# A change to a kernel

A Trainium2 kernel in raw Bass. Each change is traced through the code before it is run; then its result is given, and at the end why.

## The inputs

From the reference program:

~~~python
kernel_name = 'mk_macaron_d1_jaxref_r4_82e7c3'
_drawn_inputs = setup_inputs
def setup_inputs(seed: int=0):
    np.random.seed(seed)
    _w = jnp.asarray
    def _L0_attn_setup():
        import jax, jax.numpy as jnp
        import numpy as np
        B, L, E, H = (1, 1024, 256, 16)
        D = E // H
        EPS = 1e-06
        key = jax.random.key(seed)
        k1, k2, k3 = jax.random.split(key, 3)
        x = jax.random.normal(k1, (B, L, E), dtype=jnp.float32)
        qkv_w = jax.random.normal(k2, (E, 3 * E), dtype=jnp.float32) / np.sqrt(E)
        qkv_b = jnp.zeros((3 * E,), dtype=jnp.float32)
        out_w = jax.random.normal(k3, (E, E), dtype=jnp.float32) / np.sqrt(E)
        out_b = jnp.zeros((E,), dtype=jnp.float32)
        return {'x': x, 'qkv_w': qkv_w, 'qkv_b': qkv_b, 'out_w': out_w, 'out_b': out_b}
    _L0_attn_in = _L0_attn_setup()
    def _L0_ffn_setup():
        import jax, jax.numpy as jnp
        import numpy as np
        DIM = 256
        HIDDEN = 768
        SCALE = 1.0 / 127.0
        def _dequant(w_int, dtype):
            return w_int.astype(dtype) * jnp.asarray(SCALE, dtype)
        key = jax.random.key(seed)
        k_x, k_g, k_u, k_d = jax.random.split(key, 4)
        x = jax.random.normal(k_x, (4, 512, DIM), dtype=jnp.float32)
        w_gate = jax.random.randint(k_g, (HIDDEN, DIM), -127, 128, dtype=jnp.int32)
        w_up = jax.random.randint(k_u, (HIDDEN, DIM), -127, 128, dtype=jnp.int32)
        w_down = jax.random.randint(k_d, (DIM, HIDDEN), -127, 128, dtype=jnp.int32)
        return {'x': x, 'w_gate': w_gate, 'w_up': w_up, 'w_down': w_down}
    _L0_ffn_in = _L0_ffn_setup()
    _d = {'L0_attn_x': _L0_attn_in['x'], 'L0_attn_qkv_w': _L0_attn_in['qkv_w'], 'L0_attn_qkv_b': _L0_attn_in['qkv_b'], 'L0_attn_out_w': _L0_attn_in['out_w'], 'L0_attn_out_b': _L0_attn_in['out_b'], 'L0_ffn_w_gate': _L0_ffn_in['w_gate'], 'L0_ffn_w_up': _L0_ffn_in['w_up'], 'L0_ffn_w_down': _L0_ffn_in['w_down']}
    _x0 = _d['L0_attn_x']
    _d['L0_attn_x'] = jax.random.normal(jax.random.fold_in(jax.random.key(seed), 1), (8, 1024, 256), dtype=_x0.dtype)
    del _x0
    return _d
def setup_inputs(seed=0):
    import zlib
    import numpy as np
    out = dict(_drawn_inputs(seed))
    spreads = {'L0_attn_qkv_b': (0.0, 2.0), 'L0_attn_out_b': (0.0, 2.0)}
    factors = {'L0_attn_qkv_w': 24.792, 'L0_attn_out_w': 8.0}
    for name, (base, spread) in spreads.items():
        noise = np.random.default_rng([zlib.crc32(name.encode()), seed]).standard_normal(out[name].shape)
        drawn = base * np.exp(spread * noise) if base else spread * noise
        out[name] = jnp.asarray(drawn.astype(out[name].dtype))
    for name, factor in factors.items():
        out[name] = (out[name] * factor).astype(out[name].dtype)
    return out
~~~

## The kernel

This version passes the check below. Parts that the changes do not touch are left out, as marked.

~~~python
from contextlib import ExitStack
import concourse.bass as bass
from concourse import mybir
FP32 = mybir.dt.float32
FP16 = mybir.dt.float16
I32 = mybir.dt.int32
ALU = mybir.AluOpType
ACT = mybir.ActivationFunctionType
AX = mybir.AxisListType
P = 128
B, L, E, H = 8, 1024, 256, 16
D = E // H
F = 768
HALF = L // 2
T = HALF // P
KE = E // P
KF = F // P
LN_EPS = 1e-5
DEN_EPS = 1e-6
W_SCALE = 1.0 / 127.0
XN_UP = 1024.0
H_UP = 0.5
W_UP = 1024.0
O_UP = 4.0
LIMITS = ((128.0, 0.0), (128.0, 0.0), (128.0, 0.0), (16.0, 2.0 ** -6), (16.0, 2.0 ** -6), (4096.0, 0.0))
NL = len(LIMITS)
BIG = 0
TR = 4
DOWN = 6
NUM = 6
STATE = 7
LAG = 2
NS = 2 * KF
N_LN = 6
N_GU = 4 * KF
N_DN = 8
N_CH = 2 * T
N_PROJ = 8
N_VP = 4
def build(nc, x, w_gate, w_up, w_down, w_qkv, b_cols, b_v, w_out, b_out, out):
    x_t = x.rearrange("b (h t p) e -> b h p t e", h=2, p=P)
    out_t = out.rearrange("b (h t p) e -> b h p t e", h=2, p=P)
    with ExitStack() as ctx:
        def sb(name, shape, dt=FP32):
            return ctx.enter_context(nc.sbuf_tensor(name, shape, dt))
        def sem(name):
            return ctx.enter_context(nc.semaphore(name))
        ps = ctx.enter_context(nc.psum_tensor("ps", [P, 8, 512], FP32))
        wg = sb("wg", [P, KE, F])
        wu = sb("wu", [P, KE, F])
        wd = sb("wd", [P, KF, E])
        wqkv = sb("wqkv", [P, KE, 3 * E])
        wo = sb("wo", [P, KE, E])
        bqk = sb("bqk", [P, 4])
        minus_bqk = sb("minus_bqk", [P, 4])
        bv_row = sb("bv_row", [1, E])
        bo_row = sb("bo_row", [1, E])
        bv = sb("bv", [P, E])
        bo = sb("bo", [P, E])
        ident = sb("ident", [P, P])
        ident16 = sb("ident16", [P, P], FP16)
        causal = sb("causal", [P, P])
        same_head = sb("same_head", [P, P])
        parity = sb("parity", [P, 2])
        ones = sb("ones", [P, HALF])
        minus_half = sb("minus_half", [P, T])
        den_eps = sb("den_eps", [P, 1])
        wg16 = sb("wg16", [P, KE, F], FP16)
        wu16 = sb("wu16", [P, KE, F], FP16)
        wd16 = sb("wd16", [P, KF, E], FP16)
# ... lines 71 to 100 left out
        elu_m = sb("elu_m", [P, 2, HALF])
# ... lines 102 to 123 left out
        ffn_w_ready = sem("ffn_w_ready")
        consts_ready = sem("consts_ready")
        setup_steps = sem("setup_steps")
        bias_rows_done = sem("bias_rows_done")
        bias_ready = sem("bias_ready")
        limits_ready = sem("limits_ready")
        absmax_ready = sem("absmax_ready")
        check_steps = sem("check_steps")
        branch_ready = sem("branch_ready")
        att_hi_done = sem("att_hi_done")
        ffn_w16_ready = sem("ffn_w16_ready")
        split_ready = sem("split_ready")
        x_loaded = [sem("x_loaded_a"), sem("x_loaded_b")]
        x_stored = [sem("x_stored_a"), sem("x_stored_b")]
        stats_done = sem("stats_done")
        sums_done = sem("sums_done")
        mean_done = sem("mean_done")
        var_ready = sem("var_ready")
        rstd_ready = sem("rstd_ready")
        xn_ready = sem("xn_ready")
# ... lines 144 to 153 left out
        o_hi_done = sem("o_hi_done")
        o_lo_done = sem("o_lo_done")
        dn_done = sem("dn_done")
        res_done = sem("res_done")
        xb_done = sem("xb_done")
        vp_done = sem("vp_done")
        v_done = sem("v_done")
        proj_done = sem("proj_done")
        relu_done = sem("relu_done")
        elu_done = sem("elu_done")
        kq_done = sem("kq_done")
        kt_done = sem("kt_done")
        ktok_done = sem("ktok_done")
        qz_done = sem("qz_done")
        kcum_done = sem("kcum_done")
        z_done = sem("z_done")
        den_done = sem("den_done")
        den_copied = sem("den_copied")
        rden_done = sem("rden_done")
# ... lines 173 to 181 left out
        def either(eng, program):
            eng.wait_ge(branch_ready, 1)
            split = eng.value_load(use_split[0:1, 0:1], min_val=0, max_val=1)
            with eng.If(split == 0):
                program(False)
            with eng.Else():
                program(True)
        def v_heads(t, f):
            return v_tok[:, t, f * 8:f * 8 + 8, 0:D]
        def v_padded(t, h):
            flat = v_tok[:, t].rearrange("p h d -> p (h d)")
            at = 2 * D * h - D * (h % 2)
            return flat[:, at:at + 2 * D]
        @block.sync
        def _(sp):
            def load_ffn(i, dst, src):
                sp.dma_start(dst[:, :, :].bitcast(I32),
                             src.rearrange("(k p) n -> p k n", p=P)).then_inc(ffn_w_loaded[i], 16)
            sp.dma_start(xin[:, 0], x_t[0, 0]).then_inc(x_loaded[0], 16)
            load_ffn(0, wg, w_gate)
            sp.dma_start(bqk[:, :], b_cols).then_inc(biases_loaded, 16)
            sp.dma_start(bv_row[:, :], b_v).then_inc(biases_loaded, 16)
            sp.dma_start(bo_row[:, :], b_out).then_inc(biases_loaded, 16)
# ... lines 205 to 224 left out
        def _(pool):
# ... lines 226 to 236 left out
            nc.gpsimd.affine_select(out=heads, in_=heads, compare_op=ALU.is_ge, fill=0.0,
                                    base=0, pattern=[[-D, P // D], [0, D]], channel_multiplier=1).then_inc(consts_ready, 1)
            pool.wait_ge(consts_ready, 2)
            nc.gpsimd.affine_select(out=heads, in_=heads, compare_op=ALU.is_ge, fill=0.0,
                                    base=D - 1, pattern=[[D, P // D], [0, D]], channel_multiplier=-1).then_inc(consts_ready, 1)
            def pow_rstd(at):
                pool.wait_ge(var_ready, at)
                nc.gpsimd.tensor_tensor(rstd[:, :], var_eps[:, :], minus_half[:, :], ALU.pow).then_inc(rstd_ready, 1)
            def add_b_out(b, h):
                pool.wait_ge(res_done, b * N_DN + (2 * h + 2 + 2))
                nc.gpsimd.tensor_tensor(xb[:, h], xr[:, h], bo[:, :].unsqueeze(1).broadcast_to([P, T, E]),
                                        ALU.add).then_inc(xb_done, 1)
            def attention_in(b, h):
                for f in range(KE):
                    pool.wait_ge(kq_done, b * N_PROJ + (4 * h + f + 1 + 2))
                    for v in range(2):
                        last = nc.gpsimd.tensor_tensor(qz[:, f, v, :], qT[:, f, :],
                                                       parity[:, v:v + 1].broadcast_to([P, HALF]), ALU.mult)
                    last.then_inc(qz_done, 1)
                for f in range(KE):
                    pool.wait_ge(kcum_done, b * 4 + (2 * h + f + 1))
                    nc.gpsimd.tensor_tensor(z[:, f, :], qT[:, f, :], kcum[:, h, f, :], ALU.mult).then_inc(z_done, 1)
            def lo_of_h(split, b, ffn, tiles):
                if split:
                    for s in tiles:
                        pool.wait_ge(h_hi_done, b * N_GU + (NS * ffn + s + 1))
                        nc.gpsimd.tensor_tensor(hT16[:, s // KF, s % KF, 1, :], h32[:, s % 2, :],
                                                hT16[:, s // KF, s % KF, 0, :], ALU.subtract).then_inc(h_lo_done, 1)
            def lo_of_o(split, b, h, chunks):
                if split:
                    for c in chunks:
                        tok = slice(c * P, c * P + P)
                        pool.wait_ge(o_hi_done, b * N_CH + (T * h + c + 1))
                        nc.gpsimd.tensor_tensor(oT16[:, :, 1, tok], o32[:, :, tok], oT16[:, :, 0, tok],
                                                ALU.subtract).then_inc(o_lo_done, 1)
            def program(split):
                with pool.Fori(0, B) as b:
                    ln = b * N_LN
                    lo_of_h(split, b, 0, range(1))
                    pow_rstd(ln + 2)
                    lo_of_h(split, b, 0, range(1, 8))
                    pow_rstd(ln + 3)
                    lo_of_h(split, b, 0, range(8, NS))
                    attention_in(b, 0)
                    pow_rstd(ln + 4)
                    add_b_out(b, 0)
                    lo_of_o(split, b, 0, range(1))
                    add_b_out(b, 1)
                    lo_of_o(split, b, 0, range(1, T))
                    attention_in(b, 1)
                    pow_rstd(ln + 5)
                    lo_of_o(split, b, 1, range(T))
                    lo_of_h(split, b, 1, range(2))
                    pow_rstd(ln + 6)
                    lo_of_h(split, b, 1, range(2, 5))
                    pow_rstd(ln + 7)
                    lo_of_h(split, b, 1, range(5, NS))
            pow_rstd(1)
            for i, (w, w16) in enumerate(((wg, wg16), (wu, wu16), (wd, wd16))):
                pool.wait_ge(ffn_w_ready, i + 1)
                nc.gpsimd.tensor_scalar(w16[:, :, :], w[:, :, :], LIMITS[i][0], -LIMITS[i][0], ALU.min,
                                        ALU.max).then_inc(ffn_w16_ready, 1)
            pool.wait_ge(limits_ready, 1)
            nc.gpsimd.partition_all_reduce(absmax_all[:, :], absmax[:, :], P,
                                           bass.bass_isa.ReduceOp.max).then_inc(absmax_ready, 1)
            either(pool, program)
        @block.scalar
        def _(act):
            def copy_xt(split, h, at):
                act.wait_ge(xt_done, at)
                if split:
                    nc.scalar.activation(xT16[:, h, :, 0, :], tr16[:, 0], ACT.Copy).then_inc(xt_copied, 1)
                else:
                    nc.scalar.activation(xT[:, h], ps[:, TR:TR + KE, :], ACT.Copy).then_inc(xt_copied, 1)
            def hi_of_xn(split, at):
                if split:
                    act.wait_ge(xn_ready, at)
                    nc.scalar.activation(xn16[:, :, 0, :], xn[:, :, :], ACT.Copy).then_inc(xn_hi_done, 1)
            def hi_of_h(split, b, ffn, s):
                if split:
                    act.wait_ge(h_done, b * N_GU + (NS * ffn + s + 1 + 2))
                    nc.scalar.activation(hT16[:, s // KF, s % KF, 0, :], h32[:, s % 2, :],
                                         ACT.Copy).then_inc(h_hi_done, 1)
            def gate(split, b, ffn, tiles, xn_at=None, copy=None):
                c_gate = W_SCALE / XN_UP
                for s in tiles:
                    n = NS * ffn + s
                    act.wait_ge(gu_done, b * N_GU + (n + 1))
                    act.wait_ge(h_done, b * N_GU + (n - 1 + 2))
                    nc.scalar.activation(silu[:, s % 2, :], ps[:, BIG + 2 * (s % 2), :], ACT.Silu,
                                         scale=c_gate).then_inc(silu_done, 1)
                    if s == tiles[-1] and xn_at is not None:
                        hi_of_xn(split, xn_at)
                    if s == tiles[-1] and copy is not None:
                        copy_xt(split, *copy)
                    hi_of_h(split, b, ffn, s)
            def attention(split, b, h, next_h, next_ln):
                c_att = 1.0 / (XN_UP * (W_UP if split else 1.0))
                for j in range(4):
                    bias = bqk[:, j:j + 1]
                    minus_bias = minus_bqk[:, j:j + 1]
                    act.wait_ge(proj_done, b * N_PROJ + (4 * h + j + 1))
                    act.wait_ge(kq_done, b * N_PROJ + (4 * h + j - 1 + 2))
                    nc.scalar.activation(elu_m[:, j % 2, :], ps[:, BIG + j, :], ACT.Relu, bias=minus_bias,
                                         scale=-c_att).then_inc(relu_done, 1)
                    nc.scalar.activation(elu_r[:, j % 2, :], ps[:, BIG + j, :], ACT.Relu, bias=bias, scale=c_att)
                    act.wait_ge(relu_done, b * N_PROJ + (4 * h + j + 1))
                    nc.scalar.activation(elu_e[:, j % 2, :], elu_m[:, j % 2, :], ACT.Exp,
                                         scale=-1.0).then_inc(elu_done, 1)
                for i in range(2):
                    act.wait_ge(kt_done, b * N_VP + (2 * h + i + 1))
                    nc.scalar.activation(k_tok[:, 2 * i:2 * i + 2, :],
                                         ps[:, TR + i, :].rearrange("p (t e) -> p t e", t=2),
                                         ACT.Copy).then_inc(ktok_done, 1)
                act.wait_ge(den_done, b * 2 + (h + 1))
                nc.scalar.activation(den[:, :, :], ps[:, TR:TR + KE, :], ACT.Identity,
                                     bias=den_eps[:, 0:1]).then_inc(den_copied, 1)
                hi_of_xn(split, next_ln)
                for c in range(T):
                    if c == 2:
                        copy_xt(split, next_h, next_ln)
                    if split:
                        tok = slice(c * P, c * P + P)
                        act.wait_ge(o_done, b * N_CH + (T * h + c + 1))
                        nc.scalar.activation(oT16[:, :, 0, tok], o32[:, :, tok], ACT.Copy).then_inc(o_hi_done, 1)
            def program(split):
                copy_xt(split, 0, 1)
                if split:
                    for w, w16 in ((wqkv, wqkv16), (wo, wo16)):
                        nc.scalar.activation(w16[:, :, 0, :], w[:, :, :], ACT.Copy, scale=W_UP).then_inc(att_hi_done, 1)
                with act.Fori(0, B) as b:
                    ln = b * N_LN
                    gate(split, b, 0, range(3), xn_at=ln + 2)
                    gate(split, b, 0, range(3, 5))
                    copy_xt(split, 1, ln + 2)
                    gate(split, b, 0, range(5, 10), xn_at=ln + 3)
                    gate(split, b, 0, range(10, NS), copy=(0, ln + 3))
                    nc.scalar.activation(spare_exp[:, 0:1], den_eps[:, 0:1], ACT.Exp)
                    attention(split, b, 0, 1, ln + 4)
                    attention(split, b, 1, 0, ln + 5)
                    gate(split, b, 1, range(4), xn_at=ln + 6)
                    gate(split, b, 1, range(4, 6), copy=(1, ln + 6))
                    gate(split, b, 1, range(6, 9), xn_at=ln + 7)
                    gate(split, b, 1, range(9, NS))
                    copy_xt(split, 0, ln + 7)
            def float32_of(i, w):
                act.wait_ge(ffn_w_loaded[i], 16)
                nc.scalar.activation(w[:, :, :], w[:, :, :].bitcast(I32), ACT.Copy).then_inc(ffn_w_ready, 1)
            float32_of(0, wg)
            float32_of(1, wu)
            hi_of_xn(True, 1)
            float32_of(2, wd)
            either(act, program)
        @block.vector
        def _(dve):
            def lo_of_attention_weights():
                for i, (w, w16) in enumerate(((wqkv, wqkv16), (wo, wo16))):
                    dve.wait_ge(att_hi_done, i + 1)
                    last = nc.vector.scalar_tensor_tensor(out=w16[:, :, 1, :], in0=w[:, :, :], scalar=W_UP,
                                                          in1=w16[:, :, 0, :], op0=ALU.mult, op1=ALU.subtract)
                last.then_inc(split_ready, 1)
            def ln_stats(src, at, load=None):
                up = XN_UP
                if load is not None:
                    dve.wait_ge(*load)
                for t in range(T):
                    last = nc.vector.bn_stats(stats[:, t, :], src[:, t, :])
                last.then_inc(stats_done, 1)
                dve.wait_ge(stats_done, at)
                mean_e, dev_e, mean_o, dev_o = (stats[:, :, i] for i in (1, 2, 4, 5))
                nc.vector.tensor_tensor(mean2[:, :], mean_e, mean_o, ALU.add)
                nc.vector.tensor_tensor(gap[:, :], mean_e, mean_o, ALU.subtract)
                nc.vector.scalar_tensor_tensor(out=dev[:, :], in0=dev_e, scalar=E * LN_EPS, in1=dev_o,
                                               op0=ALU.add, op1=ALU.add).then_inc(sums_done, 1)
                dve.wait_ge(sums_done, at)
                nc.vector.tensor_scalar(mean[:, :], mean2[:, :], 0.5, None, ALU.mult)
                nc.vector.scalar_tensor_tensor(out=gap2[:, :], in0=gap[:, :], scalar=0.25 / (up * up), in1=gap[:, :],
                                               op0=ALU.mult, op1=ALU.mult).then_inc(mean_done, 1)
                dve.wait_ge(mean_done, at)
                nc.vector.scalar_tensor_tensor(out=var_eps[:, :], in0=dev[:, :], scalar=1.0 / (E * up * up), in1=gap2[:, :],
                                               op0=ALU.mult, op1=ALU.add).then_inc(var_ready, 1)
            def ln_apply(src, at, before=None):
                dve.wait_ge(rstd_ready, at)
                if before is not None:
                    dve.wait_ge(xt_done, before)
                for t in range(T):
                    last = nc.vector.tensor_scalar(xn[:, t, :], src[:, t, :], mean[:, t:t + 1],
                                                   rstd[:, t:t + 1], ALU.subtract, ALU.mult)
                last.then_inc(xn_ready, 1)
            def lo_of_xn(split, at):
                if split:
                    dve.wait_ge(xn_hi_done, at)
                    nc.vector.tensor_tensor(xn16[:, :, 1, :], xn[:, :, :], xn16[:, :, 0, :],
                                            ALU.subtract).then_inc(xn_lo_done, 1)
            def lo_of_xt(split, h, at):
                if split:
                    dve.wait_ge(xt_done, at)
                    nc.vector.tensor_copy(xT16[:, h, :, 1, :], tr16[:, 1]).then_inc(xt_lo_done, 1)
            def gate_times_up(split, b, ffn, tiles):
                c_up = W_SCALE * (H_UP if split else 1.0) / XN_UP
                for s in tiles:
                    n = NS * ffn + s
                    dve.wait_ge(silu_done, b * N_GU + (n + 1))
                    if split:
                        dve.wait_ge(h_lo_done, b * N_GU + (n - 1 + 2))
                    nc.vector.scalar_tensor_tensor(out=h32[:, s % 2, :] if split else hT[:, s // KF, s % KF, :],
                                                   in0=ps[:, BIG + 2 * (s % 2) + 1, :],
                                                   scalar=c_up, in1=silu[:, s % 2, :],
                                                   op0=ALU.mult, op1=ALU.mult).then_inc(h_done, 1)
            def residual(split, b, ffn, h):
                c_down = 0.5 * W_SCALE / (H_UP if split else 1.0)
                if ffn == 0:
                    dve.wait_ge(x_stored[h], b * 16 + 16)
                for i in range(2):
                    src = (xr if ffn else xin)[:, h, 2 * i:2 * i + 2, :]
                    dve.wait_ge(dn_done, b * N_DN + (4 * ffn + 2 * h + i + 1))
                    nc.vector.scalar_tensor_tensor(out=xr[:, h, 2 * i:2 * i + 2, :],
                                                   in0=ps[:, DOWN + i, :].rearrange("p (t e) -> p t e", t=2),
                                                   scalar=c_down, in1=src,
                                                   op0=ALU.mult, op1=ALU.add).then_inc(res_done, 1)
            def q_or_k(b, h, tiles):
                for j in tiles:
                    dst = (qT, kT)[j // 2][:, j % 2, :]
                    dve.wait_ge(elu_done, b * N_PROJ + (4 * h + j + 1))
                    nc.vector.tensor_tensor(dst, elu_e[:, j % 2, :], elu_r[:, j % 2, :], ALU.add).then_inc(kq_done, 1)
            def v_bank(split, b, h, i):
                c_att = 1.0 / (XN_UP * (W_UP if split else 1.0))
                dve.wait_ge(vp_done, b * N_VP + (2 * h + i + 1))
                for t in (2 * i, 2 * i + 1):
                    last = nc.vector.scalar_tensor_tensor(
                        out=v_tok[:, t, :, 0:D],
                        in0=ps[:, TR + i, (t % 2) * E:(t % 2) * E + E].rearrange("p (h d) -> p h d", d=D),
                        scalar=c_att, in1=bv[:, :].rearrange("p (h d) -> p h d", d=D),
                        op0=ALU.mult, op1=ALU.add)
                last.then_inc(v_done, 1)
            def k_and_v(split, b, h):
                q_or_k(b, h, range(2, 3))
                v_bank(split, b, h, 0)
                q_or_k(b, h, range(3, 4))
                v_bank(split, b, h, 1)
            def scan(b, h):
                for f in range(KE):
                    dve.wait_ge(kq_done, b * N_PROJ + (4 * h + 2 + f + 1 + 2))
                    if h:
                        dve.wait_ge(kcum_done, b * 4 + (f + 1))
                    nc.vector.tensor_tensor_scan(kcum[:, h, f, :], ones[:, :], kT[:, f, :],
                                                 kcum[:, 0, f, HALF - 1:HALF] if h else 0.0,
                                                 ALU.mult, ALU.add).then_inc(kcum_done, 1)
            def attention_chunks(split, b, h, ln, next_h):
                o = o32 if split else oT
                for c in range(T):
                    n = T * h + c
                    for i in range(2):
                        dve.wait_ge(s_done, b * 2 * N_CH + (2 * n + i + 1))
                        nc.vector.tensor_tensor(
                            scores[:, 2 * i:2 * i + 2].rearrange("p g f v q -> p (g f v) q"),
                            ps[:, BIG + 2 * i:BIG + 2 * i + 2, :].rearrange("p g (x q) -> p (g x) q", q=P),
                            causal[:, :].unsqueeze(1).broadcast_to([P, 8, P]), ALU.mult).then_inc(masked, 1)
                    if n < N_CH - 1:
                        dve.wait_ge(ku_done, b * (N_CH - 1) + (n + 1))
                        nc.vector.tensor_tensor(state[:, :, :],
                                                ps[:, STATE, 0:KE * P].rearrange("p (f e) -> p f e", f=KE),
                                                same_head[:, :].unsqueeze(1).broadcast_to([P, KE, P]),
                                                ALU.mult).then_inc(state_done, 1)
                    tok = slice(c * P, c * P + P)
                    if c == 0:
                        ln_apply(xr[:, next_h], ln, ln - 1)
                        dve.wait_ge(den_copied, b * 2 + (h + 1))
                    if c == 1:
                        lo_of_xn(split, ln)
                    if c == 2:
                        lo_of_xt(split, next_h, ln)
                    nc.vector.reciprocal(rden[:, :, tok], den[:, :, tok]).then_inc(rden_done, 1)
                    dve.wait_ge(rden_done, b * N_CH + (n + 1))
                    dve.wait_ge(pv_done, b * N_CH + (n + 1))
                    nc.vector.scalar_tensor_tensor(out=o[:, :, tok],
                                                   in0=ps[:, NUM, 0:KE * P].rearrange("p (f q) -> p f q", f=KE),
                                                   scalar=O_UP if split else 1.0, in1=rden[:, :, tok],
                                                   op0=ALU.mult, op1=ALU.mult).then_inc(o_done, 1)
                if h:
                    nc.vector.memset(state[:, :, :], 0.0).then_inc(state_done, 1)
            def attention_residual(split, b, h):
                c_op = 1.0 / (O_UP * W_UP) if split else 1.0
                dve.wait_ge(xb_done, b * 2 + (h + 1))
                for i in range(2):
                    dve.wait_ge(op_done, b * N_VP + (2 * h + i + 1))
                    nc.vector.scalar_tensor_tensor(out=xr[:, h, 2 * i:2 * i + 2, :],
                                                   in0=ps[:, TR + i, :].rearrange("p (t e) -> p t e", t=2),
                                                   scalar=c_op, in1=xb[:, h, 2 * i:2 * i + 2, :],
                                                   op0=ALU.mult, op1=ALU.add).then_inc(res2_done, 1)
            def own_residual(b, ffn, h):
                dve.wait_ge(res_done, b * N_DN + (4 * ffn + 2 * h + 2 + 2))
            nc.vector.memset(ones[:, :], 1.0).then_inc(setup_steps, 1)
            nc.vector.memset(state[:, :, :], 0.0).then_inc(state_done, 1)
# ... lines 531 to 544 left out
            def largest(i, w):
                return nc.vector.tensor_reduce(absmax[:, i:i + 1], w, AX.XY if i < NL - 1 else AX.X, ALU.max,
                                               apply_absolute_value=True)
            dve.wait_ge(ffn_w_ready, 1)
            largest(0, wg[:, :, :])
            dve.wait_ge(biases_loaded, 16 * 3)
            nc.vector.tensor_scalar(minus_bqk[:, :], bqk[:, :], -1.0, None, ALU.mult)
            dve.wait_ge(bias_rows_done, 1)
            nc.vector.tensor_copy(bv[:, :], ps[:, TR, 0:E])
            nc.vector.tensor_copy(bo[:, :], ps[:, TR, E:2 * E]).then_inc(bias_ready, 1)
            ln_apply(xin[:, 0], 1)
            dve.wait_ge(ffn_w_ready, 2)
            largest(1, wu[:, :, :])
            lo_of_xn(True, 1)
            dve.wait_ge(bias_ready, 1)
            largest(NL - 1, bv[:, :])
            dve.wait_ge(ffn_w_ready, 3)
            largest(2, wd[:, :, :])
            dve.wait_ge(att_w_loaded[0], 16)
            largest(3, wqkv[:, :, :])
            dve.wait_ge(att_w_loaded[1], 16)
            last = largest(4, wo[:, :, :])
            last.then_inc(limits_ready, 1)
            dve.wait_ge(absmax_ready, 1)
            nc.vector.tensor_tensor(below[:, :], absmax_all[0:1, :], upper[:, :], ALU.is_le)
            nc.vector.tensor_tensor(above[:, :], absmax_all[0:1, :], lower[:, :], ALU.is_ge).then_inc(check_steps, 1)
            dve.wait_ge(check_steps, 1)
            nc.vector.tensor_tensor(within[:, :], below[:, :], above[:, :], ALU.mult).then_inc(check_steps, 1)
            dve.wait_ge(check_steps, 2)
            nc.vector.tensor_reduce(all_within[:, :], within[:, :], AX.X, ALU.min).then_inc(check_steps, 1)
            dve.wait_ge(check_steps, 3)
            nc.vector.tensor_copy(use_split[:, :], all_within[:, :]).then_inc(branch_ready, 1)
            def program(split):
                lo_of_xt(split, 0, 1)
                if split:
                    lo_of_attention_weights()
                with dve.Fori(0, B) as b:
                    ln = b * N_LN
                    gate_times_up(split, b, 0, range(1))
                    ln_stats(xin[:, 1], ln + 2, (x_loaded[1], b * 16 + 16))
                    gate_times_up(split, b, 0, range(1, 2))
                    ln_apply(xin[:, 1], ln + 2, ln + 1)
                    gate_times_up(split, b, 0, range(2, 3))
                    lo_of_xn(split, ln + 2)
                    gate_times_up(split, b, 0, range(3, 5))
                    lo_of_xt(split, 1, ln + 2)
                    gate_times_up(split, b, 0, range(5, 8))
                    residual(split, b, 0, 0)
                    own_residual(b, 0, 0)
                    ln_stats(xr[:, 0], ln + 3)
                    gate_times_up(split, b, 0, range(8, 9))
                    ln_apply(xr[:, 0], ln + 3, ln + 2)
                    gate_times_up(split, b, 0, range(9, 10))
                    lo_of_xn(split, ln + 3)
                    gate_times_up(split, b, 0, range(10, NS))
                    lo_of_xt(split, 0, ln + 3)
                    q_or_k(b, 0, range(2))
                    residual(split, b, 0, 1)
                    k_and_v(split, b, 0)
                    scan(b, 0)
                    own_residual(b, 0, 1)
                    ln_stats(xr[:, 1], ln + 4)
                    attention_chunks(split, b, 0, ln + 4, 1)
                    q_or_k(b, 1, range(2))
                    attention_residual(split, b, 0)
                    k_and_v(split, b, 1)
                    scan(b, 1)
                    dve.wait_ge(res2_done, b * 4 + 2)
                    ln_stats(xr[:, 0], ln + 5)
                    attention_chunks(split, b, 1, ln + 5, 0)
                    gate_times_up(split, b, 1, range(2))
                    attention_residual(split, b, 1)
                    dve.wait_ge(res2_done, b * 4 + 4)
                    ln_stats(xr[:, 1], ln + 6)
                    gate_times_up(split, b, 1, range(2, 3))
                    ln_apply(xr[:, 1], ln + 6, ln + 5)
                    gate_times_up(split, b, 1, range(3, 4))
                    lo_of_xn(split, ln + 6)
                    gate_times_up(split, b, 1, range(4, 6))
                    lo_of_xt(split, 1, ln + 6)
                    ln_stats(xin[:, 0], ln + 7, (x_loaded[0], b * 16 + 32))
                    gate_times_up(split, b, 1, range(6, 7))
                    ln_apply(xin[:, 0], ln + 7, ln + 6)
                    gate_times_up(split, b, 1, range(7, 8))
                    residual(split, b, 1, 0)
                    gate_times_up(split, b, 1, range(8, 9))
                    lo_of_xn(split, ln + 7)
                    gate_times_up(split, b, 1, range(9, NS))
                    lo_of_xt(split, 0, ln + 7)
                    residual(split, b, 1, 1)
            either(dve, program)
        @block.tensor
        def _(pe):
            HI, LO = 0, 1
            def product(dst, terms):
                for i, (stationary, moving) in enumerate(terms):
                    last = nc.tensor.matmul(dst, stationary, moving, start=(i == 0), stop=(i == len(terms) - 1))
                return last
            def transpose_xn(split, at):
                if split:
                    pe.wait_ge(xn_lo_done, at)
                    for r in (HI, LO):
                        for f in range(KE):
                            for t in range(T):
                                last = nc.tensor.transpose(tr16[:, r, f, t * P:t * P + P],
                                                           xn16[:, t, r, f * P:f * P + P], ident16[:, :])
                else:
                    pe.wait_ge(xn_ready, at)
                    for f in range(KE):
                        for t in range(T):
                            last = nc.tensor.transpose(ps[:, TR + f, t * P:t * P + P],
                                                       xn[:, t, f * P:f * P + P], ident[:, :])
                last.then_inc(xt_done, 1)
            def wait_xt(split, at):
                pe.wait_ge(xt_copied, at)
                if split:
                    pe.wait_ge(xt_lo_done, at)
            def gate_up(split, b, ffn, s):
                h, m = divmod(s, KF)
                pe.wait_ge(h_done, b * N_GU + (NS * ffn + s - 1 + 2))
                cols = slice(m * P, m * P + P)
                for j in range(2):
                    if split:
                        w = (wg16, wu16)[j]
                        terms = [(w[:, k, cols], xT16[:, h, k, r, :]) for k in range(KE) for r in (HI, LO)]
                    else:
                        w = (wg, wu)[j]
                        terms = [(w[:, k, cols], xT[:, h, k, :]) for k in range(KE)]
                    last = product(ps[:, BIG + 2 * (s % 2) + j, :], terms)
                last.then_inc(gu_done, 1)
            def down(split, b, ffn, s):
                h, k = divmod(s, KF)
                pe.wait_ge(h_lo_done if split else h_done, b * N_GU + (NS * ffn + s + 1 + 2))
                for i in range(2):
                    if k == 0:
                        pe.wait_ge(res_done, b * N_DN + (4 * ffn + 2 * h + i - 1 + 2))
                    for t in (2 * i, 2 * i + 1):
                        tok = slice(t * P, t * P + P)
                        dst = ps[:, DOWN + i, (t % 2) * E:(t % 2) * E + E]
                        parts = [hT16[:, h, k, r, tok] for r in (HI, LO)] if split else [hT[:, h, k, tok]]
                        for r, part in enumerate(parts):
                            last = nc.tensor.matmul(dst, part, (wd16 if split else wd)[:, k, :],
                                                    start=(k == 0 and r == 0 and t % 2 == 0), stop=(k == KF - 1),
                                                    skip_group_check=True)
                    if k == KF - 1:
                        last.then_inc(dn_done, 1)
            pairs = ((HI, HI), (HI, LO), (LO, HI))
            def q_or_k(split, h, j):
                col = j * P
                if split:
                    terms = [(wqkv16[:, k, s, col:col + P], xT16[:, h, k, r, :])
                             for k in range(KE) for s, r in pairs]
                else:
                    terms = [(wqkv[:, k, col:col + P], xT[:, h, k, :]) for k in range(KE)]
                product(ps[:, BIG + j, :], terms).then_inc(proj_done, 1)
            def q_or_k_after_ffn(split, b):
                for j in range(4):
                    if j % 2 == 0:
                        pe.wait_ge(h_done, b * N_GU + (NS - LAG + j // 2 + 1 + 2))
                    q_or_k(split, 0, j)
                    if j == 0:
                        down(split, b, 0, NS - 1)
            def v_and_k(split, b, h):
                for i in range(2):
# ... lines 709 to 716 left out
                    last.then_inc(vp_done, 1)
                pe.wait_ge(kq_done, b * N_PROJ + (4 * h + 4 + 2))
                for i in range(2):
                    pe.wait_ge(v_done, b * N_VP + (2 * h + i + 1))
                    for t in (2 * i, 2 * i + 1):
                        for f in range(KE):
# ... lines 723 to 725 left out
            def chunks(split, b, h, next_ln):
                pe.wait_ge(qz_done, b * 4 + (2 * h + 2))
                for c in range(T):
                    n = T * h + c
# ... lines 730 to 739 left out
                    if n == 0:
                        pe.wait_ge(res_done, b * N_DN + (4 + 2))
                    else:
                        pe.wait_ge(o_done, b * N_CH + n)
                    for f in range(KE):
                        nc.tensor.matmul(ps[:, NUM, f * P:f * P + P], state[:, f, :], qT[:, f, tok],
                                         start=(f == 0), stop=False, skip_group_check=True)
                    if c == 0:
                        pe.wait_ge(ktok_done, b * N_VP + (2 * h + 2))
                    if n < N_CH - 1:
                        for f in range(KE):
# ... lines 751 to 754 left out
                    if c == 0:
                        pe.wait_ge(z_done, b * 4 + (2 * h + 2))
                        for f in range(KE):
                            last = nc.tensor.matmul(ps[:, TR + f, :], same_head[:, :], z[:, f, :],
                                                    start=True, stop=True)
                        last.then_inc(den_done, 1)
                    if c == 2:
                        pe.wait_ge(den_copied, b * 2 + (h + 1))
                        transpose_xn(split, next_ln)
                    for i in range(2):
                        pe.wait_ge(masked, b * 2 * N_CH + (2 * n + i + 1))
                        for g in (2 * i, 2 * i + 1):
                            for f in range(KE):
# ... lines 768 to 773 left out
            def output(split, b, h):
                for i in range(2):
                    for t in (2 * i, 2 * i + 1):
                        tok = slice(t * P, t * P + P)
                        pe.wait_ge(o_lo_done if split else o_done, b * N_CH + (T * h + t + 1))
                        if split:
                            terms = [(oT16[:, f, s, tok], wo16[:, f, r, :]) for f in range(KE) for s, r in pairs]
                        else:
                            terms = [(oT[:, f, tok], wo[:, f, :]) for f in range(KE)]
                        last = product(ps[:, TR + i, (t % 2) * E:(t % 2) * E + E], terms)
                    last.then_inc(op_done, 1)
            pe.wait_ge(biases_loaded, 16 * 3)
            pe.wait_ge(setup_steps, 1)
            nc.tensor.matmul(ps[:, TR, 0:E], ones[0:1, 0:P], bv_row[:, :], start=True, stop=True)
            nc.tensor.matmul(ps[:, TR, E:2 * E], ones[0:1, 0:P], bo_row[:, :], start=True,
                             stop=True).then_inc(bias_rows_done, 1)
            def program(split):
                if split:
                    pe.wait_ge(ffn_w16_ready, 3)
                transpose_xn(split, 1)
                with pe.Fori(0, B) as b:
                    ln = b * N_LN
                    wait_xt(split, ln + 1)
                    for s in range(NS):
                        if s == KF:
                            wait_xt(split, ln + 2)
                        gate_up(split, b, 0, s)
                        if s == 4:
                            transpose_xn(split, ln + 2)
                        if s >= LAG:
                            down(split, b, 0, s - LAG)
                    transpose_xn(split, ln + 3)
                    down(split, b, 0, NS - 2)
                    wait_xt(split, ln + 3)
                    if split:
                        pe.wait_ge(split_ready, 1)
                    q_or_k_after_ffn(split, b)
                    v_and_k(split, b, 0)
                    chunks(split, b, 0, ln + 4)
                    wait_xt(split, ln + 4)
                    q_or_k(split, 1, 0)
                    q_or_k(split, 1, 1)
                    output(split, b, 0)
                    q_or_k(split, 1, 2)
                    q_or_k(split, 1, 3)
                    pe.wait_ge(res2_done, b * 4 + 2)
                    v_and_k(split, b, 1)
                    chunks(split, b, 1, ln + 5)
                    wait_xt(split, ln + 5)
                    for s in range(NS):
                        if s == KF:
                            wait_xt(split, ln + 6)
                        gate_up(split, b, 1, s)
                        if s == 1:
                            output(split, b, 1)
                        if s == 5:
                            transpose_xn(split, ln + 6)
                        if s >= LAG:
                            down(split, b, 1, s - LAG)
                    down(split, b, 1, NS - 2)
                    transpose_xn(split, ln + 7)
                    down(split, b, 1, NS - 1)
            either(pe, program)
_OUT = ((B, L, E), "float32")
def kernel(**inputs):
# ... lines 839 to 842 left out
    bias = a["L0_attn_qkv_b"]
# ... lines 844 to 856 left out
    args = [nc.dram_tensor(k, v.shape, mybir.dt.from_np(v.dtype), kind="ExternalInput").ap()
            for k, v in arrays.items()]
    args.append(nc.dram_tensor("out", _OUT[0], mybir.dt.from_np(np.dtype(_OUT[1])), kind="ExternalOutput").ap())
# ... lines 860 to 863 left out
~~~

## The check

Each version is built for the chip and then run in the instruction-level simulator with its race detector on. The run must end, and the outputs must be finite and agree with the reference within bounds. A version can fail by a data race, a semaphore race, a deadlock, NaN or inf, wrong values, a read of memory that it has not written, or a refusal by the build. The simulator fills memory that was never written with NaN and refuses most reads of bytes that still belong to an earlier tile.

## Change 1, to the kernel above

~~~diff
--- before.py
+++ after.py
@@ -53,6 +53,7 @@
         wo = sb("wo", [P, KE, E])
         bqk = sb("bqk", [P, 4])
         minus_bqk = sb("minus_bqk", [P, 4])
+        bqk_up = sb("bqk_up", [P, 4])
         bv_row = sb("bv_row", [1, E])
         bo_row = sb("bo_row", [1, E])
         bv = sb("bv", [P, E])
@@ -130,8 +131,10 @@
         absmax_ready = sem("absmax_ready")
         check_steps = sem("check_steps")
         branch_ready = sem("branch_ready")
+        bqk_up_ready = sem("bqk_up_ready")
         att_hi_done = sem("att_hi_done")
-        ffn_w16_ready = sem("ffn_w16_ready")
+        wg16_ready = sem("wg16_ready")
+        wd16_ready = sem("wd16_ready")
         split_ready = sem("split_ready")
         x_loaded = [sem("x_loaded_a"), sem("x_loaded_b")]
         x_stored = [sem("x_stored_a"), sem("x_stored_b")]
@@ -160,6 +163,7 @@
         v_done = sem("v_done")
         proj_done = sem("proj_done")
         relu_done = sem("relu_done")
+        min_done = sem("min_done")
         elu_done = sem("elu_done")
         kq_done = sem("kq_done")
         kt_done = sem("kt_done")
@@ -288,14 +292,13 @@
                     lo_of_o(split, b, 1, range(T))
                     lo_of_h(split, b, 1, range(2))
                     pow_rstd(ln + 6)
-                    lo_of_h(split, b, 1, range(2, 5))
+                    lo_of_h(split, b, 1, range(2, 8))
                     pow_rstd(ln + 7)
-                    lo_of_h(split, b, 1, range(5, NS))
+                    lo_of_h(split, b, 1, range(8, NS))
             pow_rstd(1)
-            for i, (w, w16) in enumerate(((wg, wg16), (wu, wu16), (wd, wd16))):
-                pool.wait_ge(ffn_w_ready, i + 1)
-                nc.gpsimd.tensor_scalar(w16[:, :, :], w[:, :, :], LIMITS[i][0], -LIMITS[i][0], ALU.min,
-                                        ALU.max).then_inc(ffn_w16_ready, 1)
+            pool.wait_ge(ffn_w_ready, 1)
+            nc.gpsimd.tensor_scalar(wg16[:, :, :], wg[:, :, :], LIMITS[0][0], -LIMITS[0][0], ALU.min,
+                                    ALU.max).then_inc(wg16_ready, 1)
             pool.wait_ge(limits_ready, 1)
             nc.gpsimd.partition_all_reduce(absmax_all[:, :], absmax[:, :], P,
                                            bass.bass_isa.ReduceOp.max).then_inc(absmax_ready, 1)
@@ -337,12 +340,16 @@
                     minus_bias = minus_bqk[:, j:j + 1]
                     act.wait_ge(proj_done, b * N_PROJ + (4 * h + j + 1))
                     act.wait_ge(kq_done, b * N_PROJ + (4 * h + j - 1 + 2))
-                    nc.scalar.activation(elu_m[:, j % 2, :], ps[:, BIG + j, :], ACT.Relu, bias=minus_bias,
-                                         scale=-c_att).then_inc(relu_done, 1)
+                    if j % 2 == 0:
+                        nc.scalar.activation(elu_m[:, 0, :], ps[:, BIG + j, :], ACT.Relu, bias=minus_bias,
+                                             scale=-c_att).then_inc(relu_done, 1)
+                    else:
+                        act.wait_ge(min_done, b * 4 + (2 * h + j // 2 + 1))
                     nc.scalar.activation(elu_r[:, j % 2, :], ps[:, BIG + j, :], ACT.Relu, bias=bias, scale=c_att)
-                    act.wait_ge(relu_done, b * N_PROJ + (4 * h + j + 1))
+                    if j % 2 == 0:
+                        act.wait_ge(relu_done, b * 4 + (2 * h + j // 2 + 1))
                     nc.scalar.activation(elu_e[:, j % 2, :], elu_m[:, j % 2, :], ACT.Exp,
-                                         scale=-1.0).then_inc(elu_done, 1)
+                                         scale=c_att if j % 2 else -1.0).then_inc(elu_done, 1)
                 for i in range(2):
                     act.wait_ge(kt_done, b * N_VP + (2 * h + i + 1))
                     nc.scalar.activation(k_tok[:, 2 * i:2 * i + 2, :],
@@ -376,8 +383,8 @@
                     attention(split, b, 1, 0, ln + 5)
                     gate(split, b, 1, range(4), xn_at=ln + 6)
                     gate(split, b, 1, range(4, 6), copy=(1, ln + 6))
-                    gate(split, b, 1, range(6, 9), xn_at=ln + 7)
-                    gate(split, b, 1, range(9, NS))
+                    gate(split, b, 1, range(6, 10), xn_at=ln + 7)
+                    gate(split, b, 1, range(10, NS))
                     copy_xt(split, 0, ln + 7)
             def float32_of(i, w):
                 act.wait_ge(ffn_w_loaded[i], 16)
@@ -454,6 +461,10 @@
                                                    in0=ps[:, DOWN + i, :].rearrange("p (t e) -> p t e", t=2),
                                                    scalar=c_down, in1=src,
                                                    op0=ALU.mult, op1=ALU.add).then_inc(res_done, 1)
+            def min_of(b, h, j):
+                dve.wait_ge(proj_done, b * N_PROJ + (4 * h + j + 1))
+                nc.vector.tensor_scalar(elu_m[:, 1, :], ps[:, BIG + j, :], bqk_up[:, j:j + 1], 0.0,
+                                        ALU.add, ALU.min).then_inc(min_done, 1)
             def q_or_k(b, h, tiles):
                 for j in tiles:
                     dst = (qT, kT)[j // 2][:, j % 2, :]
@@ -470,6 +481,7 @@
                         op0=ALU.mult, op1=ALU.add)
                 last.then_inc(v_done, 1)
             def k_and_v(split, b, h):
+                min_of(b, h, 3)
                 q_or_k(b, h, range(2, 3))
                 v_bank(split, b, h, 0)
                 q_or_k(b, h, range(3, 4))
@@ -555,6 +567,7 @@
             ln_apply(xin[:, 0], 1)
             dve.wait_ge(ffn_w_ready, 2)
             largest(1, wu[:, :, :])
+            nc.vector.tensor_scalar(wu16[:, :, :], wu[:, :, :], LIMITS[1][0], -LIMITS[1][0], ALU.min, ALU.max)
             lo_of_xn(True, 1)
             dve.wait_ge(bias_ready, 1)
             largest(NL - 1, bv[:, :])
@@ -575,8 +588,12 @@
             dve.wait_ge(check_steps, 3)
             nc.vector.tensor_copy(use_split[:, :], all_within[:, :]).then_inc(branch_ready, 1)
             def program(split):
+                nc.vector.tensor_scalar(bqk_up[:, :], bqk[:, :], XN_UP * (W_UP if split else 1.0), None,
+                                        ALU.mult).then_inc(bqk_up_ready, 1)
+                dve.wait_ge(bqk_up_ready, 1)
                 lo_of_xt(split, 0, 1)
                 if split:
+                    nc.vector.tensor_copy(wd16[:, :, :], wd[:, :, :]).then_inc(wd16_ready, 1)
                     lo_of_attention_weights()
                 with dve.Fori(0, B) as b:
                     ln = b * N_LN
@@ -598,14 +615,18 @@
                     lo_of_xn(split, ln + 3)
                     gate_times_up(split, b, 0, range(10, NS))
                     lo_of_xt(split, 0, ln + 3)
-                    q_or_k(b, 0, range(2))
+                    q_or_k(b, 0, range(1))
+                    min_of(b, 0, 1)
                     residual(split, b, 0, 1)
+                    q_or_k(b, 0, range(1, 2))
                     k_and_v(split, b, 0)
                     scan(b, 0)
                     own_residual(b, 0, 1)
                     ln_stats(xr[:, 1], ln + 4)
                     attention_chunks(split, b, 0, ln + 4, 1)
-                    q_or_k(b, 1, range(2))
+                    q_or_k(b, 1, range(1))
+                    min_of(b, 1, 1)
+                    q_or_k(b, 1, range(1, 2))
                     attention_residual(split, b, 0)
                     k_and_v(split, b, 1)
                     scan(b, 1)
@@ -622,14 +643,14 @@
                     lo_of_xn(split, ln + 6)
                     gate_times_up(split, b, 1, range(4, 6))
                     lo_of_xt(split, 1, ln + 6)
+                    gate_times_up(split, b, 1, range(6, 8))
+                    residual(split, b, 1, 0)
                     ln_stats(xin[:, 0], ln + 7, (x_loaded[0], b * 16 + 32))
-                    gate_times_up(split, b, 1, range(6, 7))
+                    gate_times_up(split, b, 1, range(8, 9))
                     ln_apply(xin[:, 0], ln + 7, ln + 6)
-                    gate_times_up(split, b, 1, range(7, 8))
-                    residual(split, b, 1, 0)
-                    gate_times_up(split, b, 1, range(8, 9))
+                    gate_times_up(split, b, 1, range(9, 10))
                     lo_of_xn(split, ln + 7)
-                    gate_times_up(split, b, 1, range(9, NS))
+                    gate_times_up(split, b, 1, range(10, NS))
                     lo_of_xt(split, 0, ln + 7)
                     residual(split, b, 1, 1)
             either(dve, program)
@@ -674,6 +695,8 @@
                 last.then_inc(gu_done, 1)
             def down(split, b, ffn, s):
                 h, k = divmod(s, KF)
+                if split and ffn == 0 and s == 0:
+                    pe.wait_ge(wd16_ready, 1)
                 pe.wait_ge(h_lo_done if split else h_done, b * N_GU + (NS * ffn + s + 1 + 2))
                 for i in range(2):
                     if k == 0:
@@ -789,7 +812,7 @@
                              stop=True).then_inc(bias_rows_done, 1)
             def program(split):
                 if split:
-                    pe.wait_ge(ffn_w16_ready, 3)
+                    pe.wait_ge(wg16_ready, 1)
                 transpose_xn(split, 1)
                 with pe.Fori(0, B) as b:
                     ln = b * N_LN
~~~

### Trace

1. The hunks, in order.
 - New SBUF `bqk_up` [P,4].
 - Semaphores `bqk_up_ready`, `wg16_ready`, `wd16_ready` and `min_done` are added; `ffn_w16_ready` goes.
 - Pool: the FFN-1 split at `pow_rstd(ln + 7)` moves from tile 5 to tile 8. Setup keeps only the `wg16` conversion.
 - ACT: odd j no longer writes `elu_m`; it waits on `min_done`, and Exp takes `scale=c_att`. FFN-1 gate ranges become 6–9 and 10–11.
 - DVE: `min_of` writes `elu_m[:, 1, :]` from bank BIG+j, for j=1 and j=3. `wu16` is made in setup; `bqk_up` and (split only) `wd16` are made in `program`. The first two q tiles are separated, and the FFN-1 tail is reordered.
 - PE: waits on `wg16_ready`, and on `wd16_ready` in `down`.

2. `bqk_up`. Writer: `tensor_scalar(bqk_up, bqk, XN_UP * ...)` at the top of both branches, followed by `dve.wait_ge(bqk_up_ready, 1)`. Its input `bqk` was already waited for by `dve.wait_ge(biases_loaded, 16 * 3)`. The Trainium skill's VectorE page warns that a same-engine [P,1] scalar can be read stale without a semaphore; this wait supplies one. The buffer adds 16 bytes per partition.

3. Is the odd-j arithmetic the same? Before: exp(-relu(-c·ps - b)) = exp(min(c·ps + b, 0)). Now `elu_m` holds min(ps + b/c, 0), and Exp multiplies by c. With split, 1/c = 1024·1024; without it, 1024. Both are powers of two and `c_att` uses the same `split` expression, so the scales match. Even j keeps -1.0. Operands of `min_of`: one PSUM tensor, one SBUF pointer scalar, one immediate, fp32 SBUF output. One PSUM tensor input is allowed on VectorE.

4. Counts. `min_done` rises twice per (b, h), in the order j=1, j=3. The ACT wait `b * 4 + (2 * h + j // 2 + 1)` gives 1, 2 for b=0 h=0; 3, 4 for h=1; 31, 32 for b=7 h=1. `relu_done` now rises only for j=0 and j=2, and its wait uses the same b*4 formula: 1, 2, 3, 4, up to 32. No other printed line waits on `relu_done`.

5. Can `min_of` overwrite `elu_m[:, 1]` while Exp still reads it? For j=3: `min_of(b, h, 3)` opens `k_and_v`, and the preceding `q_or_k(..., range(1, 2))` waited `elu_done` ≥ 8b+4h+2, so Exp of j=1 is complete. For j=1: the preceding `q_or_k(..., range(1))` waited ≥ 8b+4h+1, which follows the earlier j=3 Exp on ACT's in-order queue. Closed at both slots.

6. PSUM banks. Could DVE and ACT meet in BIG+1 or BIG+3? ACT's `elu_r` read for odd j comes after its `min_done` wait, so the accesses are serial. During `min_of(…,3)` ACT may read BIG+2, another bank. DVE reads only after `proj_done` for that j. PE reuses the banks in `chunks`; `v_and_k` first waits `kq_done` for 4h+4+2, meaning all four tiles, and tile 3's `kq_done` follows its Exp, hence both bank reads. The score lines in `chunks` are left out, but the printed wait precedes them in PE order.

7. Cycle in attention, h=0? DVE finishes tile 0, then `min_of(1)` needs `proj_done` 2. PE issues j=0, `down(NS-1)`, j=1; that `down` needs `h_lo_done` of tile 11, which Pool and ACT provide before their attention parts. ACT at j=1 waits `kq_done` ≥ 2; the +2 offset means this needs no tile of this half, and `min_done` ≥ 1 arrives from DVE. DVE's `residual(0,1)` needs `dn_done` 4, issued by PE before j=1. Then q tile 1; ACT j=2 needs tile 0, j=3 needs tile 1 and `min_done` 2; DVE reaches `min_of(3)` directly after tile 1, needing only PE's j=3. That matmul does not wait on it.

8. The same for h=1. PE: j=0, j=1, `output(0)`, j=2, j=3, then `res2_done`. DVE: tile 0, min 1, tile 1, `attention_residual` (needs `op_done` from `output`), min 3. `output` depends on o tiles already produced by `attention_chunks`, converted by ACT and Pool before their h=1 work. No wait points backward.

9. `wu16` has no semaphore of its own. Who orders it before PE's read in `gate_up`? It is written on DVE after `ffn_w_ready` ≥ 2. Later DVE instructions raise `limits_ready`, and finally `branch_ready`. PE enters `program` only after `either` waits `branch_ready`. The PSUM page states VectorE's queue is strict FIFO, and increments attached to engine instructions fire on completion; the increment also goes through the `absmax_ready` round trip. Ordered. `wg16` comes from Pool and has its direct PE wait on `wg16_ready`.

10. `wd16`: written only when split, from `wd`, whose `ffn_w_ready` ≥ 3 DVE waited in setup. First PE read is `down(split, b, 0, 0)` at s=2, whose `pe.wait_ge(wd16_ready, 1)` stands first; later downs follow it in PE order. In iterations 1–7 the wait is already met. Dropping the clamp is harmless because split implies |wd| ≤ 128, and integers of that size are exact in fp16. DVE writes it before the loop, needing nothing from PE's loop. `lo_of_attention_weights` next needs only ACT's pre-loop work.

11. FFN-1 tail, split, run by tile. Gate s needs `h_lo_done` through s-2.
 - Tiles 6, 7 need lo 4, 5; Pool now does lo 2–7 without a pow in between.
 - `residual(1,0)` needs `down` of tile 5, issued by PE at s=7 after `gate_up(7)`; it needs lo 5. Available.
 - `ln_stats(ln+7)` then raises `var_ready`. Pool does lo 7, then the pow.
 - DVE gate 8 needs lo 6 and PE's `gate_up(8)`, which precedes `down(6)`; `down(6)` itself waits on the residual already done.
 - `ln_apply` takes rstd; ACT at s=9 does Silu, then `hi_of_xn` waits `xn_ready`, already ahead of DVE gate 9. Then hi of 9, and DVE's `lo_of_xn`.
 - Gate 10 needs lo 8, after Pool's pow. No cycle.
 Without split the lo steps vanish and the remaining order is shorter.

12. Does the reorder harm statistics or data? `mean` is rewritten only after `ln_apply(ln+6)`, earlier on DVE. `rstd` is rewritten after the new `var_ready`. `residual(1,0)` touches `xr`, whereas `ln_stats` reads `xin[:, 0]`. The sync lines that load `xin` are left out; the residual now comes no later relative to that load's wait, so a load waiting on it would be freed earlier. xn reuse is guarded by `dve.wait_ge(xt_done, before)`.

13. Weighing: no fault found. The riskiest new accesses are DVE's overwrite of `elu_m[:, 1]`, closed by the `elu_done` wait of the preceding `q_or_k`, and PE's `wu16` read, closed by `eng.wait_ge(branch_ready, 1)`. Forecast: the build succeeds and the outputs agree with the reference. Residual doubt lies in the lines left out.

Verdict before the run: it passes the check (chance of passing: 91 in 100).

### Result

The version passed the check.

## Why change 1 passed

A near version failed with a data race:

~~~text
PsumBankConflict: PSUM bank conflict (core 0): Activation READ(ps) and the earlier DVE READ(ps) both use PSUM bank 1, partitions 0-31, and nothing orders them: the earlier instruction is DVE instruction #111 and engine Activation is only synchronized with DVE instructions through #109.
[cut]
~~~

From that version to this one:

~~~diff
--- before.py
+++ after.py
@@ -344,6 +344,9 @@
                         nc.scalar.activation(elu_m[:, 0, :], ps[:, BIG + j, :], ACT.Relu, bias=minus_bias,
                                              scale=-c_att).then_inc(relu_done, 1)
+                    else:
+                        act.wait_ge(min_done, b * 4 + (2 * h + j // 2 + 1))
                     nc.scalar.activation(elu_r[:, j % 2, :], ps[:, BIG + j, :], ACT.Relu, bias=bias, scale=c_att)
-                    act.wait_ge(min_done if j % 2 else relu_done, b * 4 + (2 * h + j // 2 + 1))
+                    if j % 2 == 0:
+                        act.wait_ge(relu_done, b * 4 + (2 * h + j // 2 + 1))
                     nc.scalar.activation(elu_e[:, j % 2, :], elu_m[:, j % 2, :], ACT.Exp,
                                          scale=c_att if j % 2 else -1.0).then_inc(elu_done, 1)
~~~

It could most easily have broken where ACT and DVE now both read the same `proj` bank. For odd j, DVE's `min_of` reads `ps[:, BIG + j, :]` after `proj_done`, and ACT's `elu_r` activation reads the same bank, also after `proj_done`. What makes the order is `act.wait_ge(min_done, b * 4 + (2 * h + j // 2 + 1))`, standing before the `elu_r` read.

The near version had the same wait, but after the `elu_r` read. That protected Exp's use of `elu_m` and left the two bank reads unordered. Its message says just this: "Activation READ(ps) and the earlier DVE READ(ps) both use PSUM bank 1", with ACT synchronized only through #109 and the DVE read at #111. With `BIG = 0`, bank 1 is j=1. The message names no line, but ACT's only printed read of bank 1 is `elu_r` at j=1, and the wait that the repair moves is the one on `min_of`, so the pair is `elu_r` and `min_of`.

The deciding rule comes from the Trainium skill's PSUM page and agrees with the message: two engines may not access one bank and quadrant at once, reads against reads included. That page reports that ScalarE reads colliding with VectorE reads raised the error on chip, so the near version would likely harm a run there (not run on a chip).

The trace in hindsight. The forecast was right. Step 6 decided it: "ACT's `elu_r` read for odd j comes after its `min_done` wait, so the accesses are serial." Step 4's counts recount correctly, 1, 2, 3, 4 up to 32. Step 13 named the `elu_m` overwrite and `wu16` as riskiest, while the near version broke at the bank closed in step 6. Step 7's reading of the +2 offset and step 10's "split implies |wd| ≤ 128" rest partly on left-out lines (initial increments, and the setting of `upper`), as do steps 6 and 12 for the score matmuls and the `xin` load. The simulator pass settles those doubts for the tested run.

To carry over. When work on a PSUM bank moves from one engine to another, check that the new wait stands before every access of the other engine to that bank, reads included, and not just before the use of the moved result.
